# A change to a kernel

A Trainium2 kernel in raw Bass. Each change is traced through the code before it is run; then its result is given, and at the end why.

## The inputs

From the reference program:

~~~python
kernel_name = 'mk_vit_tower_d1_tok_img256_r4_f797e7'
~~~

The reference program's inputs, by name, type and shape:

~~~text
x: float32 [64, 1, 96, 96]
L0_tok_conv_w: float32 [4, 1, 2, 2]
L0_tok_conv_b: float32 [4]
L0_tok_wq: float32 [64, 64]
L0_tok_bq: float32 [64]
L0_tok_wk: float32 [64, 64]
L0_tok_bk: float32 [64]
L0_tok_wv: float32 [64, 64]
L0_tok_bv: float32 [64]
L0_tok_wo: float32 [64, 64]
L0_tok_bo: float32 [64]
L0_attn_nu_log: float32 [64]
L0_attn_theta_log: float32 [64]
L0_attn_gamma_log: float32 [64]
L0_attn_B_re: float32 [64, 64]
L0_attn_B_im: float32 [64, 64]
L0_attn_C_re: float32 [64, 64]
L0_attn_C_im: float32 [64, 64]
L0_ffn_ln1_w: float32 [64]
L0_ffn_ln2_w: float32 [64]
L0_ffn_wq: float32 [64, 64]
L0_ffn_wk: float32 [32, 64]
L0_ffn_wv: float32 [32, 64]
L0_ffn_wo: float32 [64, 64]
L0_ffn_router_w: float32 [8, 64]
L0_ffn_w1: float32 [8, 170, 64]
L0_ffn_w2: float32 [8, 64, 170]
L0_ffn_w3: float32 [8, 170, 64]
~~~

## The kernel

This version passes the check below. Parts that the changes do not touch are left out, as marked.

~~~python
import numpy as np
from contextlib import ExitStack
import concourse.bass as bass
from concourse import mybir
D = 64
S = 144
IMAGES = 64
SIDE = 96
PAIRS = 4
GROUPS = IMAGES // (2 * PAIRS)
ROUNDS = GROUPS // 2
W = PAIRS * S
HW = W // 2
HS = S // 2
QA = 128
QB = S - QA
BANDS = SIDE // 8
CH = 4
NH, NKV, HD = 4, 2, 16
HP = 32
NE, HID = 8, 170
UT = 128 // NE
TILES = -(-HID // UT)
EH = TILES * 128
CHUNKS = 3
CW = 2 * W // CHUNKS
QW = CW // 2
TC = 96
NTC = W // TC
C_ID, C_AVG, C_CEN, C_HM, C_ROPE, C_PRI, C_NEG = 0, 128, 256, 384, 392, 680, 688
C_DUP = C_NEG + S
C_END = C_DUP + 256
def constants():
# ... lines 34 to 44 left out
    c[:, C_ROPE:C_ROPE + S] = np.tile(np.cos(emb).T, (8, 1))
    c[:, C_ROPE + S:C_ROPE + 2 * S] = np.tile(np.sin(emb).T, (8, 1))
# ... lines 47 to 58 left out
NR = 14
(R_WQ, R_WK, R_WO, R_CRE, R_CIM, R_WQ2, R_WK2, R_WV2, R_WO2, R_WO3, R_RT, R_BRE, R_BIM, R_WV) = range(NR)
NV = 9
V_BQ, V_BK, V_BV, V_BO, V_NU, V_TH, V_GA, V_L1, V_L2 = range(NV)
V_CW, V_CB = NV, NV + 4 * CH
V_END = V_CB + CH
def lay_out(a):
# ... lines 66 to 84 left out
    for k, n in enumerate(("tok_bq", "tok_bk", "tok_bv", "tok_bo", "attn_nu_log", "attn_theta_log", "attn_gamma_log",
                           "ffn_ln1_w", "ffn_ln2_w")):
        v[:, k] = np.tile(a["L0_" + n], 2)
# ... lines 88 to 96 left out
def vit_tower(nc, x, small, vectors, up1, up3, down, consts, experts, out):
    fp32, bf16, f32r = mybir.dt.float32, mybir.dt.bfloat16, mybir.dt.float32r
    ALU, ACT, AX = mybir.AluOpType, mybir.ActivationFunctionType, mybir.AxisListType
    PI = float(np.pi)
    ctx = ExitStack()
    with ctx:
        def sb(name, shape, dt=fp32):
            return ctx.enter_context(nc.sbuf_tensor(name, shape, dt))
        class Count:
            def __init__(self, name, per):
                self.sem, self.per = ctx.enter_context(nc.semaphore(name)), per
            def at(self, r, n, st=0):
                return r * (2 * self.per) + st * self.per + n
        def one(name):
            return ctx.enter_context(nc.semaphore(name))
        cst = sb("cst", [128, C_END])
        ident = cst[:, C_ID:C_ID + 128]
# ... lines 114 to 119 left out
        wt = sb("wt", [128, NR - 1, 128])
# ... lines 121 to 136 left out
        rot_cos, rot_sin = sb("rot_cos", [128, S]), sb("rot_sin", [128, S])
        decay = sb("decay", [128, W])
        def both(name, shape, dt=fp32):
            return [sb(f"{name}{st}", shape, dt) for st in range(2)]
        NT = 2 * NTC
        HH = 5
        img = both("img", [TC, 768])
        y = both("y", [TC, CH, 192])
        t4 = both("t4", [128, 4, W])
        km = both("km", [128, 8, W])
# ... lines 147 to 152 left out
        k2 = both("k2", [128, W])
        vt = both("vt", [128, 2 * PAIRS, 128])
        pt = both("pt", [128, 4 * QA])
        ex = both("ex", [128, 2, 3, 4])
        rl, re, rk, rs1, rs2, rt = (both(n, [TC, NT, NE]) for n in ("rl", "re", "rk", "rs1", "rs2", "rt"))
        rm = both("rm", [TC, 6, NT])
        wtok = both("wtok", [TC, NT, 40])
        ot = both("ot", [TC, NTC, 128])
        wrow = both("wrow", [128, 2 * W], f32r)
        xs = both("xs", [128, 2 * W], f32r)
        sg = sb("sg", [128, 2, CW])
        tg = sb("tg", [128, 3, CW])
        hh = sb("hh", [128, HH, CW])
        wbs = sb("wbs", [128, 2, CW])
        zin = [t[:, 0:2] for t in km]
        z = [t[:, 2:4] for t in km]
        ab = [t[:, 4:6] for t in km]
        xn = [t[:, 6] for t in km]
        xf = [t[:, 7] for t in km]
        qf = [t[:, 2] for t in km]
# ... lines 173 to 177 left out
        pw = [(t[:, 0, 0:4 * QA], t[:, 3, 0:4 * QA]) for t in t4]
        qt = [t[:, 1, 0:4 * QA] for t in t4]
        on = [t[:, 2, 0:2 * S] for t in t4]
        kmf = [t[:, :, :].rearrange("q h w -> q (h w)") for t in km]
        up = [kmf[0][:, 0:EH], kmf[0][:, EH:2 * EH]]
        raw = kmf[1][:, 0:3 * 128].rearrange("q (a b) -> q a b", a=3)
        rot_t = kmf[1][:, 3 * 128:3 * 128 + S]
        sel_raw = kmf[1][:, 4 * 128 + S:5 * 128 + S]
        PS = ctx.enter_context(nc.psum_tensor("PS", [128, 8, 512], fp32))
# ... lines 187 to 194 left out
        s_q, s_k, s_v, s_qe, s_ke, s_ve = (Count(n, c) for n, c in (
            ("s_q", 1), ("s_k", 1), ("s_v", 1), ("s_qe", 1), ("s_ke", 2), ("s_ve", 1)))
        U1 = 2 * PAIRS
        (s_s1, s_m1, s_e1, s_i1, s_n1, s_t1, s_pt1, s_o1) = (
            Count(n, U1) for n in ("s_s1", "s_m1", "s_e1", "s_i1", "s_n1", "s_t1", "s_pt1", "s_o1"))
        s_h1 = Count("s_h1", PAIRS)
        norms = [{k: Count(f"s_{k}{n}", 1) for k in ("cen", "sq", "var", "ln", "inv", "rs", "nx")} for n in range(4)]
        s_b, s_rm, s_ra, s_sc = Count("s_b", 2), Count("s_rm", 4), Count("s_ra", 2), Count("s_sc", 2)
        s_rb, s_rc, s_y, s_h2 = Count("s_rb", 4), Count("s_rc", 2), Count("s_y", 1), Count("s_h2", 1)
        s_q2, s_k2, s_rp, s_rq, s_km = Count("s_q2", 1), Count("s_k2", 1), Count("s_rp", 4), Count("s_rq", 2), Count("s_km", 4)
        s_kd = Count("s_kd", 4)
        s_v2, s_v2e = Count("s_v2", 1), Count("s_v2e", 1)
        KINDS = 3
        U2 = PAIRS * KINDS
# ... lines 209 to 213 left out
        TOPK = 18
# ... lines 215 to 217 left out
        N = 2 * CHUNKS * TILES
# ... lines 219 to 222 left out
        def halves(st, k):
            return PS[:, 4 * st + k:4 * st + k + 2, 0:HW]
        def quads(ap):
            return ap.rearrange("q (a i s) -> q a i s", a=2, s=S)
        def psum_quads(st, k):
            return halves(st, k).rearrange("q a (i s) -> q a i s", s=S)
        def conv_rows(st, c):
            o = (c % 2) * S
            return PS[:, 4 * st + c // 2, o:o + S].rearrange("q (k i b) -> q k i b", k=3, i=PAIRS)
        def tokens(st, c):
            return xf[st].rearrange("q (i c b k) -> q c k i b", i=PAIRS, c=CH, k=3)[:, c]
        def first(ap):
            return ap.rearrange("q (i s) -> q i s", s=S)[:, :, 0:QA]
        def pair_up(ap):
            return ap.rearrange("q (a w) -> q a w", a=2)
        def per_token(t):
            return t.unsqueeze(1).unsqueeze(1).broadcast_to([128, 2, 2, S])
        def part(t, a):
            return t[:, a * HW:(a + 1) * HW]
        def last_kind(w):
            return 0 <= w < 2 * U2 and w // 2 % KINDS == KINDS - 1
        EARLY = 9
        WROW = 20
        LAG = 3
        WB = 8
        def on_pool(n):
            return n % 3 == 2
        def hidden(r, n):
            if on_pool(n):
                return s_hp.sem, s_hp.at(r, (n + 1) // 3)
            return s_hd.sem, s_hd.at(r, n + 1 - (n + 1) // 3)
# ... lines 254 to 260 left out
            def load(r, st):
                for p in range(2):
                    sp.dma_start(img[st][48 * p:48 * p + 48, :],
                                 xv[bass.ds(r * (2 * PAIRS * BANDS) + st * PAIRS * BANDS + p * half_rows, PAIRS * BANDS), :]
                                 ).then_inc(s_img[st], 16)
            def store(r, st):
                for p in range(2):
                    sp.dma_start(ov[bass.ds(r * (2 * W) + st * W + p * half_tok, W), :].rearrange("(c r) d -> r c d", r=TC),
                                 ot[st][:, :, 64 * p:64 * p + 64]).then_inc(s_out[st], 16)
# ... lines 270 to 295 left out
        def _(pool):
            nc.gpsimd.memset(eps[:, 0:1], 1e-5).then_inc(s_pset, 1)
            nc.gpsimd.memset(eps[:, 1:2], 1e-6).then_inc(s_pset, 1)
            for st in range(2):
                nc.gpsimd.memset(kbd[st][:, :, :, :], 0.0).then_inc(s_pk, 1)
            for st in range(2):
                nc.gpsimd.memset(ot[st][:, :, :], 0.0).then_inc(s_out[st], 1)
                nc.gpsimd.memset(wtok[st][:, :, :], 0.0).then_inc(s_pset, 1)
                nc.gpsimd.memset(wrow[st][:, :].bitcast(fp32), 0.0).then_inc(s_pset, 1)
            with pool.Fori(0, ROUNDS) as r:
                for st in range(2):
                    t = t4[st]
                    pool.wait_ge(s_rm.sem, s_rm.at(r, 2, st))
                    nc.gpsimd.tensor_tensor(zin[st][:, 0], t[:, 0], t[:, 1], ALU.add).then_inc(s_ra.sem, 1)
                    pool.wait_ge(s_rm.sem, s_rm.at(r, 4, st))
                    nc.gpsimd.tensor_tensor(zin[st][:, 1], t[:, 2], t[:, 3], ALU.subtract).then_inc(s_ra.sem, 1)
                for st in range(2):
                    t = t4[st]
                    pool.wait_ge(s_rb.sem, s_rb.at(r, 2, st))
                    nc.gpsimd.tensor_tensor(ab[st][:, 0], t[:, 0], t[:, 1], ALU.subtract).then_inc(s_rc.sem, 1)
                    pool.wait_ge(s_rb.sem, s_rb.at(r, 4, st))
                    nc.gpsimd.tensor_tensor(ab[st][:, 1], t[:, 2], t[:, 3], ALU.add).then_inc(s_rc.sem, 1)
                for n, dst in enumerate((q2, k2)):
                    for st in range(2):
                        t = t4[st]
                        pool.wait_ge(s_rp.sem, r * 8 + 4 * n + 2 * st + 2)
                        nc.gpsimd.tensor_tensor(dst[st][:, :], t[:, 2 * n], t[:, 2 * n + 1], ALU.add).then_inc(s_rq.sem, 1)
                hm = cst[:, C_HM:C_HM + 8].unsqueeze(1).unsqueeze(3).broadcast_to([128, PAIRS, 8, QB])
                for st in range(2):
                    pool.wait_ge(s_rq.sem, r * 4 + 2 + st + 1)
                    q = q2[st][:, :].rearrange("q (i s) -> q i s", s=S)[:, :, QA:].unsqueeze(2).broadcast_to([128, PAIRS, 8, QB])
                    nc.gpsimd.tensor_tensor(qt[st].rearrange("q (i h s) -> q i h s", i=PAIRS, h=8), q, hm, ALU.mult).then_inc(s_qt.sem, 1)
                for st in range(2):
                    pool.wait_ge(s_h3.sem, s_h3.at(r, 2 * PAIRS))
                    nc.gpsimd.tensor_tensor(h2[st][:, :], h2[st][:, :], h3[st][:, :], ALU.add).then_inc(s_h23.sem, 1)
                for n in range(2, N, 3):
                    c = n // TILES
                    pool.wait_ge(s_wbe.sem, s_wbe.at(r, c + 1))
                    pool.wait_ge(s_tg.sem, s_tg.at(r, n + 1))
                    if n >= HH:
                        pool.wait_ge(s_yo.sem, s_yo.at(r, n - HH + 1))
                    nc.gpsimd.tensor_tensor(hh[:, n % HH], tg[:, n % 3], wbs[:, c % 2], ALU.mult).then_inc(s_hp.sem, 1)
        @block.scalar
        def _(act):
            A = nc.scalar.activation
            chain = [0]
            def link(ins):
                chain[0] += 1
                ins.then_inc(s_ach, 1)
                act.wait_ge(s_ach, chain[0])
            def tap0(r, k):
                st, c = k // CH, k % CH
                if c == 0:
                    act.wait_ge(s_img[st], r * 32 + 32)
                A(y[st][:, c, :].rearrange("q (i j) -> q i j", i=4),
                  img[st][:, :].rearrange("q (i a j b) -> q i a j b", i=4, a=2, b=2)[:, :, 0, :, 0], ACT.Identity,
                  bias=cb[:, c:c + 1], scale=cw[:, 4 * c:4 * c + 1]).then_inc(s_cv0.sem, 1)
# ... lines 353 to 370 left out
            with act.Fori(0, ROUNDS) as r:
# ... lines 372 to 382 left out
                def attn1_exp(w):
                    st, u = w % 2, w // 2
                    b, p, e = PS[0:HS, 4 * st + u % 2], pw[st][u % 2], ex[st][0:HS, u % 2]
                    act.wait_ge(s_m1.sem, s_m1.at(r, w + 1))
                    if w >= 4:
                        act.wait_ge(s_t1.sem, s_t1.at(r, w - 3))
                        act.wait_ge(s_i1.sem, s_i1.at(r, w - 3))
                    for p_ in range(2):
                        t = slice(p_ * S, (p_ + 1) * S)
                        last = A(p[0:HS, t], b[:, t], ACT.Exp, bias=e[:, 0, p_:p_ + 1], accum_out=e[:, 1, p_:p_ + 1])
                    last.then_inc(s_e1.sem, 1)
                def attn1_out(w):
                    st = w % 2
                    act.wait_ge(s_t1.sem, s_t1.at(r, w + 1))
                    if w >= 2:
                        act.wait_ge(s_o1.sem, s_o1.at(r, w - 1))
                    A(pt[st][0:HS, 0:2 * S], PS[0:HS, 4 * st + 2, 0:2 * S], ACT.Copy).then_inc(s_pt1.sem, 1)
# ... lines 400 to 405 left out
                def norm(n, e):
# ... lines 407 to 414 left out
                    for st in range(2):
# ... lines 416 to 418 left out
                        if n == 1:
                            A(sq[st], rstd[st], ACT.Exp, scale=-1.0).then_inc(s["inv"].sem, 1)
                        A(rstd[st], rstd[st], ACT.Exp, scale=-0.5).then_inc(s["rs"].sem, 1)
                norm(0, 0)
                norm(1, 0)
                s = norms[2]
                for st in range(2):
                    act.wait_ge(s["sq"].sem, s["sq"].at(r, 1, st))
                    A(rms[st], sq[st], ACT.Ln, bias=eps[:, 1:2]).then_inc(s["ln"].sem, 1)
                    act.wait_ge(s["ln"].sem, s["ln"].at(r, 1, st))
                    A(rms[st], rms[st], ACT.Exp, scale=-0.5).then_inc(s["rs"].sem, 1)
                for st in range(2):
                    act.wait_ge(s_v2.sem, s_v2.at(r, 1, st))
                    A(vt[st][:, 0:PAIRS, :].rearrange("q i e -> q (i e)"), PS[:, 4 * st, :], ACT.Copy)
                    A(vt[st][0:QB, PAIRS:, :].rearrange("q i e -> q (i e)"), PS[0:QB, 4 * st + 1, :],
                      ACT.Copy).then_inc(s_v2e.sem, 1)
                for hf in range(2):
                    for st in range(2):
                        act.wait_ge(s_rq.sem, r * 4 + 2 + st + 1)
                        for h in (NH * hf, NH * hf + 1):
                            A(first(km[st][:, h]), first(k2[st][:, :]), ACT.Copy, scale=cst[:, C_HM + h:C_HM + h + 1]).then_inc(s_km.sem, 1)
                def attn2_exp(w):
                    st, u = w % 2, w // 2
                    b, p, e = PS[:, 4 * st + u % 2], pw[st][u % 2], ex[st][:, u % 2]
                    act.wait_ge(s_m2.sem, s_m2.at(r, w + 1))
                    if w >= 4:
                        act.wait_ge(s_t2.sem, s_t2.at(r, w - 3))
                        act.wait_ge(s_i2.sem, s_i2.at(r, w - 3))
                    if u % KINDS < 2:
                        for h in range(NH):
                            t = slice(h * QA, (h + 1) * QA)
                            last = A(p[:, t], b[:, t], ACT.Exp, bias=e[:, 0, h:h + 1], accum_out=e[:, 1, h:h + 1])
                    else:
                        last = A(p[:, 0:S], b[:, 0:S], ACT.Exp, bias=e[:, 0, 0:1], accum_out=e[:, 1, 0:1])
                    last.then_inc(s_e2.sem, 1)
                def attn2_out(w):
                    st, u = w % 2, w // 2
                    act.wait_ge(s_t2.sem, s_t2.at(r, w + 1))
                    if w >= 2:
                        act.wait_ge(s_o2.sem, s_o2.at(r, w - 1))
                    b = PS[:, 4 * st + 2]
                    if u % KINDS < 2:
                        A(pt[st][:, :], b, ACT.Copy).then_inc(s_pt2.sem, 1)
                    else:
                        A(pt[st][:, 0:QA], b[:, 0:QA], ACT.Copy)
                        A(pt[st][0:QB, QA:2 * QA], b[0:QB, QA:2 * QA], ACT.Copy).then_inc(s_pt2.sem, 1)
# ... lines 465 to 477 left out
                def weights_high(st, q):
                    act.wait_ge(s_wt.sem, s_wt.at(r, q + 1, st))
                    A(wrow[st][0:40, q * CW:(q + 1) * CW], PS[0:40, 5 if st else 4 + q, 0:CW], ACT.Copy).then_inc(s_wh.sem, 1)
                def weights_out(c):
                    act.wait_ge(s_wb.sem, s_wb.at(r, c + 1))
                    if c >= 2:
                        for n in (TILES * (c - 1) - 1, TILES * (c - 1) - 2, TILES * (c - 1) - 3):
                            act.wait_ge(*hidden(r, n))
                    A(wbs[:, c % 2], PS[:, 4, 0:CW], ACT.Copy).then_inc(s_wbe.sem, 1)
                def silu(n):
                    act.wait_ge(s_g.sem, s_g.at(r, n + 1))
                    if n >= 2:
                        act.wait_ge(s_tg.sem, s_tg.at(r, n - 1))
                    A(sg[:, n % 2], PS[:, n % 2, 0:CW], ACT.Silu).then_inc(s_sg.sem, 1)
# ... lines 492 to 512 left out
        def _(dve):
            V = nc.vector
            chain = [0]
            def link(ins):
                chain[0] += 1
                ins.then_inc(s_dch, 1)
                dve.wait_ge(s_dch, chain[0])
            def tap(r, k):
                st, t, c = k // (3 * CH), 1 + k % (3 * CH) // CH, k % CH
                if t == 1:
                    dve.wait_ge(s_cv0.sem, s_cv0.at(r, c + 1, st))
                else:
                    dve.wait_ge(s_cv.sem, s_cv.at(r, CH * (t - 2) + c + 1, st))
                iv = img[st][:, :].rearrange("q (i a j b) -> q i a j b", i=4, a=2, b=2)
                yc = y[st][:, c, :].rearrange("q (i j) -> q i j", i=4)
                V.scalar_tensor_tensor(out=yc, in0=iv[:, :, t // 2, :, t % 2], scalar=cw[:, 4 * c + t:4 * c + t + 1],
                                       in1=yc, op0=ALU.mult, op1=ALU.add).then_inc(s_cv.sem, 1)
# ... lines 530 to 582 left out
            with dve.Fori(0, ROUNDS) as r:
# ... lines 584 to 592 left out
                def attn1_max(w):
                    st, u = w % 2, w // 2
                    dve.wait_ge(s_s1.sem, s_s1.at(r, w + 1))
                    if w >= 4:
                        dve.wait_ge(s_e1.sem, s_e1.at(r, w - 3))
                    V.tensor_reduce(ex[st][0:HS, u % 2, 0, 0:2], PS[0:HS, 4 * st + u % 2, 0:2 * S].rearrange("q (p t) -> q p t", p=2),
                                    AX.X, ALU.max, negate=True).then_inc(s_m1.sem, 1)
                def attn1_weights(w):
                    st, u = w % 2, w // 2
                    e = ex[st][0:HS, u % 2]
                    v = pw[st][u % 2][0:HS, 0:2 * S].rearrange("q (p t) -> q p t", p=2)
                    dve.wait_ge(s_e1.sem, s_e1.at(r, w + 1))
                    V.reciprocal(e[:, 2, 0:2], e[:, 1, 0:2]).then_inc(s_i1.sem, 1)
                    dve.wait_ge(s_i1.sem, s_i1.at(r, w + 1))
                    V.tensor_tensor(v, v, e[:, 2, 0:2].unsqueeze(2).broadcast_to([HS, 2, S]), ALU.mult).then_inc(s_n1.sem, 1)
                def attn1_close(w):
                    st, i = w % 2, w // 4
                    dve.wait_ge(s_o1.sem, s_o1.at(r, w + 1))
                    V.tensor_scalar(h1[st][:, i * S:(i + 1) * S], PS[:, 4 * st + 3, 0:S], bvo[:, 0:1], None, ALU.add).then_inc(s_h1.sem, 1)
                attn1_max(0)
                attn1_max(1)
                for w in range(2 * U1 + 2):
                    if w < 2 * U1:
                        attn1_weights(w)
                    if w >= 2 and (w - 2) // 2 % 2:
                        attn1_close(w - 2)
                    if w + 2 < 2 * U1:
                        attn1_max(w + 2)
                def scale(n, dst):
                    s = norms[n]
                    for st in range(2):
                        dve.wait_ge(s["rs"].sem, s["rs"].at(r, 1, st))
                        src = halves(st, 0) if n < 2 else pair_up(h3[st][:, :])
                        V.tensor_tensor(pair_up(dst[st]), src, pair_up(rstd[st]), ALU.mult).then_inc(s["nx"].sem, 1)
                scale(0, xn)
                for st in range(2):
                    dve.wait_ge(s_b.sem, s_b.at(r, 2, st))
                    re_in, im_in = psum_quads(st, 0), psum_quads(st, 2)
                    for k, (v, c) in enumerate(((re_in, rot_cos), (im_in, rot_sin), (im_in, rot_cos), (re_in, rot_sin))):
                        V.tensor_tensor(quads(t4[st][:, k]), v, per_token(c[:, :]), ALU.mult).then_inc(s_rm.sem, 1)
                for st in range(2):
                    for k in range(2):
                        dve.wait_ge(s_ra.sem, s_ra.at(r, k + 1, st))
                        V.tensor_tensor_scan(z[st][:, k], decay[:, :], zin[st][:, k], 0.0, ALU.mult, ALU.add).then_inc(s_sc.sem, 1)
                    for k, (j, c) in enumerate(((0, rot_cos), (1, rot_sin), (0, rot_sin), (1, rot_cos))):
                        dve.wait_ge(s_sc.sem, s_sc.at(r, 2, st))
                        V.tensor_tensor(quads(t4[st][:, k]), quads(z[st][:, j]), per_token(c[:, :]), ALU.mult).then_inc(s_rb.sem, 1)
                for st in range(2):
                    dve.wait_ge(s_y.sem, s_y.at(r, 1, st))
                    V.tensor_tensor(pair_up(h2[st][:, :]), pair_up(h1[st][:, :]), halves(st, 0), ALU.add).then_inc(s_h2.sem, 1)
                for st in range(2):
                    s = norms[1]
# ... lines 645 to 653 left out
                for n, s in enumerate((s_q2, s_k2)):
                    for st in range(2):
                        dve.wait_ge(s.sem, s.at(r, 1, st))
                        for j, c in enumerate((rope_cos, rope_sin)):
                            V.tensor_tensor(quads(t4[st][:, 2 * n + j]), psum_quads(st, 2 * j), per_token(c), ALU.mult).then_inc(s_rp.sem, 1)
                for hf in range(2):
                    for st in range(2):
                        dve.wait_ge(s_rq.sem, r * 4 + 2 + st + 1)
                        for h in (NH * hf + 2, NH * hf + 3):
                            V.tensor_scalar(first(km[st][:, h]), first(k2[st][:, :]), cst[:, C_HM + h:C_HM + h + 1], None,
                                            ALU.mult).then_inc(s_kd.sem, 1)
                def attn2_max(w):
                    st, u = w % 2, w // 2
                    b, e = PS[:, 4 * st + u % 2], ex[st][:, u % 2]
                    dve.wait_ge(s_s2.sem, s_s2.at(r, w + 1))
                    if w >= 4:
                        dve.wait_ge(s_e2.sem, s_e2.at(r, w - 3))
                    if u % KINDS < 2:
                        V.tensor_reduce(e[:, 0, :], b.rearrange("q (h t) -> q h t", h=NH), AX.X, ALU.max, negate=True).then_inc(s_m2.sem, 1)
                    else:
                        V.tensor_reduce(e[:, 0, 0:1], b[:, 0:S], AX.X, ALU.max, negate=True).then_inc(s_m2.sem, 1)
                def attn2_weights(w):
                    st, u = w % 2, w // 2
                    p, e = pw[st][u % 2], ex[st][:, u % 2]
                    n = NH if u % KINDS < 2 else 1
                    dve.wait_ge(s_e2.sem, s_e2.at(r, w + 1))
                    V.reciprocal(e[:, 2, 0:n], e[:, 1, 0:n]).then_inc(s_i2.sem, 1)
                    dve.wait_ge(s_i2.sem, s_i2.at(r, w + 1))
                    if n > 1:
                        v = p.rearrange("q (h t) -> q h t", h=NH)
                        V.tensor_tensor(v, v, e[:, 2, :].unsqueeze(2).broadcast_to([128, NH, QA]), ALU.mult).then_inc(s_n2.sem, 1)
                    else:
                        V.tensor_scalar(p[:, 0:S], p[:, 0:S], e[:, 2, 0:1], None, ALU.mult).then_inc(s_n2.sem, 1)
                def attn2_values(w):
                    st, i = w % 2, w // 2 // KINDS
                    n = 2 * i + st
                    dve.wait_ge(s_o2.sem, s_o2.at(r, w + 1))
                    if i >= 1:
                        dve.wait_ge(s_at.sem, s_at.at(r, n - 1))
                    V.tensor_copy(on[st], PS[:, 4 * st + 3, 0:2 * S]).then_inc(s_on.sem, 1)
                def residual(w):
                    st, i = w % 2, w // 2 // KINDS
                    dve.wait_ge(s_at.sem, s_at.at(r, 2 * i + st + 1))
                    t = slice(i * S, (i + 1) * S)
                    V.tensor_tensor(h3[st][:, t], xl[st][:, t], PS[:, 4 * st + 3, 2 * S:3 * S], ALU.add).then_inc(s_h3.sem, 1)
                attn2_max(0)
                attn2_max(1)
                for w in range(2 * U2 + 3):
                    if w < 2 * U2:
                        attn2_weights(w)
                    if last_kind(w - 3):
                        residual(w - 3)
                    if w + 2 < 2 * U2:
                        attn2_max(w + 2)
                    if last_kind(w - 2):
                        attn2_values(w - 2)
                scale(3, flat)
                full = [TC, NT, NE]
                pri = cst[0:TC, C_PRI:C_PRI + NE].unsqueeze(1).broadcast_to(full)
                def route(st, j):
                    def wide(k):
                        return rm[st][:, k, :].unsqueeze(2).broadcast_to(full)
                    def before(st, j):
                        if j <= 2:
                            return r * 2 * TOPK + 2 * st + j
                        return r * 2 * TOPK + st * (TOPK - 2) + j + 2
# ... lines 720 to 779 left out
                def weights_low(st, q):
                    dve.wait_ge(s_wh.sem, s_wh.at(r, q + 1, st))
                    low = wrow[st][32:40, q * CW:(q + 1) * CW]
                    V.tensor_tensor(low, PS[32:40, 5 if st else 4 + q, 0:CW], low.bitcast(fp32), ALU.subtract).then_inc(s_wl.sem, 1)
                def finish(c):
                    st, q = c // CHUNKS, c % CHUNKS
                    t = slice(q * QW, (q + 1) * QW)
                    dve.wait_ge(s_yo.sem, s_yo.at(r, TILES * (c + 1)))
                    if c == 0:
                        dve.wait_ge(s_h23.sem, s_h23.at(r, 2))
                    V.tensor_tensor(h2[st][:, t], h2[st][:, t], PS[:, 6 + c % 2, 0:QW], ALU.add).then_inc(s_h4.sem, 1)
                def gate(n):
                    dve.wait_ge(s_sg.sem, s_sg.at(r, n + 1))
                    dve.wait_ge(s_u.sem, s_u.at(r, n + 1))
                    if n >= 3:
                        dve.wait_ge(*hidden(r, n - 3))
                    V.tensor_tensor(tg[:, n % 3], sg[:, n % 2], PS[:, 2 + n % 2, 0:CW], ALU.mult).then_inc(s_tg.sem, 1)
                def weigh(n):
                    c = n // TILES
                    dve.wait_ge(s_tg.sem, s_tg.at(r, n + 1))
                    dve.wait_ge(s_wbe.sem, s_wbe.at(r, c + 1))
                    if n >= HH:
                        dve.wait_ge(s_yo.sem, s_yo.at(r, n - HH + 1))
                    V.tensor_tensor(hh[:, n % HH], tg[:, n % 3], wbs[:, c % 2], ALU.mult).then_inc(s_hd.sem, 1)
# ... lines 804 to 823 left out
        def _(pe):
# ... lines 825 to 838 left out
            def product(st, k, w, src, sem):
                for a in range(2):
                    last = mm(PS[:, 4 * st + k + a, 0:HW], w, part(src, a), start=True, stop=True)
                if sem is not None:
                    last.then_inc(sem.sem, 1)
            with pe.Fori(0, ROUNDS) as r:
# ... lines 845 to 856 left out
                    pe.wait_ge(x_.sem, x_.at(r, CH))
                    product(st, 2, wt[:, R_WQ, :], xf[st], s_q)
                    product(st, 0, wt[:, R_WK, :], xf[st], s_k)
                for st in range(2):
                    pe.wait_ge(s_qe.sem, s_qe.at(r, 1, st))
                    for n in range(2 * PAIRS):
                        last = mm(PS[0:HS, 4 * st + 2 + n // 4, (n % 4) * 128:(n % 4 + 1) * 128], xf[st][:, n * HS:(n + 1) * HS],
                                  wvo[:, :], start=True, stop=True)
                    last.then_inc(s_v.sem, 1)
                def score1(w):
                    st, u = w % 2, w // 2
                    if u == 0:
                        pe.wait_ge(s_ke.sem, s_ke.at(r, 2, st))
                    if u >= 2:
                        pe.wait_ge(s_e1.sem, s_e1.at(r, w - 3))
                    mm(PS[0:HS, 4 * st + u % 2, 0:2 * S], qf[st][:, u * HS:(u + 1) * HS],
                       kbd[st][:, u // 2].rearrange("q p t -> q (p t)"), start=True, stop=True).then_inc(s_s1.sem, 1)
                def turn1(w):
                    st, u = w % 2, w // 2
                    if u == 0:
                        pe.wait_ge(s_ve.sem, s_ve.at(r, 1, st))
                    pe.wait_ge(s_n1.sem, s_n1.at(r, w + 1))
                    if w >= 2:
                        pe.wait_ge(s_pt1.sem, s_pt1.at(r, w - 1))
                    for k in range(4):
                        last = nc.tensor.transpose(PS[0:HS, 4 * st + 2, k * HS:(k + 1) * HS],
                                                   pw[st][u % 2][0:HS, k * HS:(k + 1) * HS], ident[0:HS, 0:HS])
                    last.then_inc(s_t1.sem, 1)
                def value1(w):
                    st, u = w % 2, w // 2
                    i, j = u // 2, u % 2
                    pe.wait_ge(s_pt1.sem, s_pt1.at(r, w + 1))
                    if j == 0 and i >= 1:
                        pe.wait_ge(s_h1.sem, s_h1.at(r, 2 * (i - 1) + st + 1))
                    for th in range(2):
                        for p in range(2):
                            k = 2 * p + th
                            last = mm(PS[64 * p:64 * p + 64, 4 * st + 3, j * HS:(j + 1) * HS], vt[st][0:HS, 2 * i + th, 64 * p:64 * p + 64],
                                      pt[st][0:HS, k * HS:(k + 1) * HS], start=(th == 0), stop=(th == 1))
                    last.then_inc(s_o1.sem, 1)
                for w in range(4):
                    score1(w)
                for w in range(2 * U1 + 1):
                    if w < 2 * U1:
                        turn1(w)
                    if w + 4 < 2 * U1:
                        score1(w + 4)
                    if w >= 1:
                        value1(w - 1)
                def centred(n, src, ready):
                    for st in range(2):
                        pe.wait_ge(ready.sem, ready.at(r, 2 * PAIRS - 1 + st) if n == 0 else ready.at(r, 1, st))
                        product(st, 0, centre, src[st][:, :], norms[n]["cen"])
                def var(n):
                    s = norms[n]
                    for st in range(2):
                        pe.wait_ge(s["sq"].sem, s["sq"].at(r, 1, st))
                        product(st, 2, avg, sq[st], s["var"])
# ... lines 915 to 918 left out
                    product(st, 0, wt[:, R_BRE, :], xn[st], s_b)
                    product(st, 2, wt[:, R_BIM, :], xn[st], s_b)
                for st in range(2):
                    pe.wait_ge(s_rc.sem, s_rc.at(r, 2, st))
                    for a in range(2):
                        mm(PS[:, 4 * st + a, 0:HW], wt[:, R_CRE, :], part(ab[st][:, 0], a), start=True, stop=False)
                        last = mm(PS[:, 4 * st + a, 0:HW], wt[:, R_CIM, :], part(ab[st][:, 1], a), start=False, stop=True)
                    last.then_inc(s_y.sem, 1)
                centred(1, h2, s_h2)
                var(1)
# ... lines 929 to 932 left out
                for st in range(2):
                    pe.wait_ge(s_rp.sem, r * 8 + 2 * st + 2)
                    product(st, 0, wt[:, R_WK2, :], xr[st], None)
                    product(st, 2, k_rot[:, :], xr[st], s_k2)
                for st in range(2):
                    pe.wait_ge(s_rp.sem, r * 8 + 4 + 2 * st + 2)
                    for n, (t0, t1) in enumerate(((0, QA), (QA, S))):
                        for i in range(PAIRS):
# ... lines 941 to 943 left out
                def score2(w):
                    st, u = w % 2, w // 2
                    i, kind = u // KINDS, u % KINDS
                    b = PS[:, 4 * st + u % 2]
                    if u == 0:
                        pe.wait_ge(s_v2e.sem, s_v2e.at(r, 1, st))
                    if u < 2:
                        pe.wait_ge(s_km.sem, s_km.at(r, 2 * (2 * u + st) + 2))
                        pe.wait_ge(s_kd.sem, s_kd.at(r, 2 * (2 * u + st) + 2))
                    if u >= 2:
                        pe.wait_ge(s_e2.sem, s_e2.at(r, w - 3))
                    if u == 2:
                        pe.wait_ge(s_qt.sem, s_qt.at(r, 1, st))
                    if kind < 2:
                        mm(b, q2[st][:, i * S:i * S + QA], km[st][:, NH * kind:NH * (kind + 1), i * S:i * S + QA], start=True, stop=False)
                        mm(b, ident_b[:, :], neg_b[:, 0:QA].unsqueeze(1).broadcast_to([128, NH, QA]), start=False,
                           stop=True).then_inc(s_s2.sem, 1)
                    else:
                        mm(b[:, 0:S], qt[st][:, i * QA:(i + 1) * QA], k2[st][:, i * S:(i + 1) * S], start=True, stop=False)
                        mm(b[:, QA:S], ident_b[:, :], neg_b[:, QA:S], start=False, stop=True).then_inc(s_s2.sem, 1)
                def turn2(w):
                    st, u = w % 2, w // 2
                    b, p = PS[:, 4 * st + 2], pw[st][u % 2]
                    pe.wait_ge(s_n2.sem, s_n2.at(r, w + 1))
                    if w >= 2:
                        pe.wait_ge(s_pt2.sem, s_pt2.at(r, w - 1))
                    if u % KINDS < 2:
                        for h in range(NH):
                            last = nc.tensor.transpose(b[:, h * QA:(h + 1) * QA], p[:, h * QA:(h + 1) * QA], ident)
                    else:
                        nc.tensor.transpose(b[:, 0:QA], p[:, 0:QA], ident)
                        last = nc.tensor.transpose(b[0:QB, QA:2 * QA], p[:, QA:S], ident)
                    last.then_inc(s_t2.sem, 1)
                def value2(w):
                    st, u = w % 2, w // 2
                    i, kind = u // KINDS, u % KINDS
                    b = PS[:, 4 * st + 3, 0:2 * S].rearrange("q (r s) -> q r s", r=2)
                    pe.wait_ge(s_pt2.sem, s_pt2.at(r, w + 1))
                    if kind == 0 and i >= 1:
                        pe.wait_ge(s_h3.sem, s_h3.at(r, 2 * (i - 1) + st + 1))
                    for p in range(2):
                        for kv in range(NKV):
                            e = slice(64 * p + HP * kv, 64 * p + HP * kv + HP)
                            if kind == p:
                                last = mm(b[e, :, 0:QA], vt[st][:, i, e], pt[st][:, 2 * QA * kv:2 * QA * (kv + 1)], start=True, stop=True)
                            elif kind == 2:
                                o = 2 * QB * (2 * p + kv)
                                mm(b[e, :, QA:S], vt[st][:, i, e], pt[st][:, o:o + 2 * QB], start=True, stop=False)
                                last = mm(b[e, :, QA:S], vt[st][0:QB, PAIRS + i, e], pt[st][0:QB, QA + o:QA + o + 2 * QB],
                                          start=False, stop=True)
                    last.then_inc(s_o2.sem, 1)
                def project2(w):
                    st, i = w % 2, w // 2 // KINDS
                    pe.wait_ge(s_on.sem, s_on.at(r, 2 * i + st + 1))
                    for j, k in enumerate((R_WO2, R_WO3)):
                        last = mm(PS[:, 4 * st + 3, 2 * S:3 * S], wt[:, k, :], on[st][:, j * S:(j + 1) * S], start=(j == 0),
                                  stop=(j == 1))
                    last.then_inc(s_at.sem, 1)
                for w in range(4):
                    score2(w)
                for w in range(2 * U2 + 2):
                    if w < 2 * U2:
                        turn2(w)
                    if w + 4 < 2 * U2:
                        score2(w + 4)
                    if 1 <= w <= 2 * U2:
                        value2(w - 1)
                    if last_kind(w - 2):
                        project2(w - 2)
                var(3)
                for st in range(2):
                    pe.wait_ge(norms[3]["nx"].sem, norms[3]["nx"].at(r, 1, st))
# ... lines 1016 to 1024 left out
                def weights_rows(st, q):
                    pe.wait_ge(s_wk.sem, s_wk.at(r, 2, st))
                    if st and q:
                        pe.wait_ge(s_wl.sem, s_wl.at(r, q, st))
                    for p in range(2):
                        for c in range(2):
                            o = p * QW + c * TC
                            last = mm(PS[0:40, 5 if st else 4 + q, o:o + TC], wtok[st][:, (2 * q + c) * 2 + p, :],
                                      ident[0:TC, 0:TC], start=True, stop=True)
                    last.then_inc(s_wt.sem, 1)
                def broadcast(c):
                    st, q = c // CHUNKS, c % CHUNKS
                    pe.wait_ge(s_wl.sem, s_wl.at(r, q + 1, st))
                    if c:
                        pe.wait_ge(s_wbe.sem, s_wbe.at(r, c))
                    mm(PS[:, 4, 0:CW], sel[:, :], wrow[st][:, q * CW:(q + 1) * CW], start=True, stop=True).then_inc(s_wb.sem, 1)
                def first_products(n):
                    c, k = n // TILES, n % TILES
# ... lines 1043 to 1047 left out
                    mm(g, w1h[:, e], xs[st][:, t], start=True, stop=False)
                    mm(g, w1l[:, e], xs[st][:, t], start=False, stop=True).then_inc(s_g.sem, 1)
                    if n >= 2:
                        pe.wait_ge(s_tg.sem, s_tg.at(r, n - 1))
                    mm(u, w3h[:, e], xs[st][:, t], start=True, stop=False)
                    mm(u, w3l[:, e], xs[st][:, t], start=False, stop=True).then_inc(s_u.sem, 1)
                def second_products(n):
                    c, k = n // TILES, n % TILES
                    pe.wait_ge(*hidden(r, n))
                    if k == 0 and c >= 2:
                        pe.wait_ge(s_h4.sem, s_h4.at(r, c - 1))
                    for p in range(2):
                        last = mm(PS[64 * p:64 * p + 64, 6 + c % 2, 0:QW], w2t[:, k, :], hh[:, n % HH, p * QW:(p + 1) * QW],
                                  start=(k == 0), stop=(k == TILES - 1))
                    last.then_inc(s_yo.sem, 1)
# ... lines 1063 to 1085 left out
_INS = ["x", "L0_tok_conv_w", "L0_tok_conv_b", "L0_tok_wq", "L0_tok_bq", "L0_tok_wk", "L0_tok_bk", "L0_tok_wv", "L0_tok_bv",
# ... lines 1087 to 1089 left out
def kernel(**inputs):
# ... lines 1091 to 1099 left out
    for name, a in [("x", inputs["x"]), *packed, ("consts", c), ("experts", s)]:
        a = _np.ascontiguousarray(a)
        arrays[f"in_{name}_dram"] = a
        args.append(nc.dram_tensor(f"in_{name}_dram", a.shape, _mybir.dt.from_np(a.dtype), kind="ExternalInput").ap())
    args.append(nc.dram_tensor("out_0_dram", (IMAGES, S, D), _mybir.dt.float32, kind="ExternalOutput").ap())
# ... lines 1105 to 1108 left out
~~~

## The check

Each version is built for the chip and then run in the instruction-level simulator with its race detector on. The run must end, and the outputs must be finite and agree with the reference within bounds. A version can fail by a data race, a semaphore race, a deadlock, NaN or inf, wrong values, a read of memory that it has not written, or a refusal by the build. The simulator fills memory that was never written with NaN and refuses most reads of bytes that still belong to an earlier tile.

## Change 1, to the kernel above

~~~diff
--- before.py
+++ after.py
@@ -166,7 +166,6 @@
         wbs = sb("wbs", [128, 2, CW])
         zin = [t[:, 0:2] for t in km]
         z = [t[:, 2:4] for t in km]
-        ab = [t[:, 4:6] for t in km]
         xn = [t[:, 6] for t in km]
         xf = [t[:, 7] for t in km]
         qf = [t[:, 2] for t in km]
@@ -200,9 +199,10 @@
         s_h1 = Count("s_h1", PAIRS)
         norms = [{k: Count(f"s_{k}{n}", 1) for k in ("cen", "sq", "var", "ln", "inv", "rs", "nx")} for n in range(4)]
         s_b, s_rm, s_ra, s_sc = Count("s_b", 2), Count("s_rm", 4), Count("s_ra", 2), Count("s_sc", 2)
-        s_rb, s_rc, s_y, s_h2 = Count("s_rb", 4), Count("s_rc", 2), Count("s_y", 1), Count("s_h2", 1)
-        s_q2, s_k2, s_rp, s_rq, s_km = Count("s_q2", 1), Count("s_k2", 1), Count("s_rp", 4), Count("s_rq", 2), Count("s_km", 4)
-        s_kd = Count("s_kd", 4)
+        s_rb, s_rc, s_rd = Count("s_rb", 2), one("s_rc"), one("s_rd")
+        s_y, s_h2 = Count("s_y", 1), Count("s_h2", 1)
+        s_q2, s_k2, s_rp, s_rq, s_km = Count("s_q2", 1), Count("s_k2", 1), Count("s_rp", 4), Count("s_rq", 2), Count("s_km", 2)
+        s_kd = Count("s_kd", 6)
         s_v2, s_v2e = Count("s_v2", 1), Count("s_v2e", 1)
         KINDS = 3
         U2 = PAIRS * KINDS
@@ -309,12 +309,10 @@
                     nc.gpsimd.tensor_tensor(zin[st][:, 0], t[:, 0], t[:, 1], ALU.add).then_inc(s_ra.sem, 1)
                     pool.wait_ge(s_rm.sem, s_rm.at(r, 4, st))
                     nc.gpsimd.tensor_tensor(zin[st][:, 1], t[:, 2], t[:, 3], ALU.subtract).then_inc(s_ra.sem, 1)
-                for st in range(2):
-                    t = t4[st]
-                    pool.wait_ge(s_rb.sem, s_rb.at(r, 2, st))
-                    nc.gpsimd.tensor_tensor(ab[st][:, 0], t[:, 0], t[:, 1], ALU.subtract).then_inc(s_rc.sem, 1)
-                    pool.wait_ge(s_rb.sem, s_rb.at(r, 4, st))
-                    nc.gpsimd.tensor_tensor(ab[st][:, 1], t[:, 2], t[:, 3], ALU.add).then_inc(s_rc.sem, 1)
+                for n, (st, k, j, c) in enumerate(((0, 2, 0, rot_sin), (0, 3, 1, rot_cos), (1, 2, 0, rot_sin))):
+                    pool.wait_ge(s_sc.sem, s_sc.at(r, j + 1, st))
+                    pool.wait_ge(s_ra.sem, s_ra.at(r, 2, st))
+                    nc.gpsimd.tensor_tensor(quads(t4[st][:, k]), quads(z[st][:, j]), per_token(c[:, :]), ALU.mult).then_inc(s_rc, 1)
                 for n, dst in enumerate((q2, k2)):
                     for st in range(2):
                         t = t4[st]
@@ -435,8 +433,8 @@
                 for hf in range(2):
                     for st in range(2):
                         act.wait_ge(s_rq.sem, r * 4 + 2 + st + 1)
-                        for h in (NH * hf, NH * hf + 1):
-                            A(first(km[st][:, h]), first(k2[st][:, :]), ACT.Copy, scale=cst[:, C_HM + h:C_HM + h + 1]).then_inc(s_km.sem, 1)
+                        h = NH * hf
+                        A(first(km[st][:, h]), first(k2[st][:, :]), ACT.Copy, scale=cst[:, C_HM + h:C_HM + h + 1]).then_inc(s_km.sem, 1)
                 def attn2_exp(w):
                     st, u = w % 2, w // 2
                     b, p, e = PS[:, 4 * st + u % 2], pw[st][u % 2], ex[st][:, u % 2]
@@ -611,11 +609,11 @@
                     V.tensor_scalar(h1[st][:, i * S:(i + 1) * S], PS[:, 4 * st + 3, 0:S], bvo[:, 0:1], None, ALU.add).then_inc(s_h1.sem, 1)
                 attn1_max(0)
                 attn1_max(1)
-                for w in range(2 * U1 + 2):
+                for w in range(2 * U1 + 3):
                     if w < 2 * U1:
                         attn1_weights(w)
-                    if w >= 2 and (w - 2) // 2 % 2:
-                        attn1_close(w - 2)
+                    if w >= 3 and (w - 3) // 2 % 2:
+                        attn1_close(w - 3)
                     if w + 2 < 2 * U1:
                         attn1_max(w + 2)
                 def scale(n, dst):
@@ -634,9 +632,11 @@
                     for k in range(2):
                         dve.wait_ge(s_ra.sem, s_ra.at(r, k + 1, st))
                         V.tensor_tensor_scan(z[st][:, k], decay[:, :], zin[st][:, k], 0.0, ALU.mult, ALU.add).then_inc(s_sc.sem, 1)
-                    for k, (j, c) in enumerate(((0, rot_cos), (1, rot_sin), (0, rot_sin), (1, rot_cos))):
-                        dve.wait_ge(s_sc.sem, s_sc.at(r, 2, st))
-                        V.tensor_tensor(quads(t4[st][:, k]), quads(z[st][:, j]), per_token(c[:, :]), ALU.mult).then_inc(s_rb.sem, 1)
+                    dve.wait_ge(s_sc.sem, s_sc.at(r, 2, st))
+                    V.tensor_tensor(quads(t4[st][:, 0]), quads(z[st][:, 0]), per_token(rot_cos[:, :]), ALU.mult).then_inc(s_rb.sem, 1)
+                    V.scalar_tensor_tensor(out=quads(t4[st][:, 1]), in0=quads(z[st][:, 1]), scalar=-1.0, in1=per_token(rot_sin[:, :]),
+                                           op0=ALU.mult, op1=ALU.mult).then_inc(s_rb.sem, 1)
+                V.tensor_tensor(quads(t4[1][:, 3]), quads(z[1][:, 1]), per_token(rot_cos[:, :]), ALU.mult).then_inc(s_rd, 1)
                 for st in range(2):
                     dve.wait_ge(s_y.sem, s_y.at(r, 1, st))
                     V.tensor_tensor(pair_up(h2[st][:, :]), pair_up(h1[st][:, :]), halves(st, 0), ALU.add).then_inc(s_h2.sem, 1)
@@ -659,7 +659,7 @@
                 for hf in range(2):
                     for st in range(2):
                         dve.wait_ge(s_rq.sem, r * 4 + 2 + st + 1)
-                        for h in (NH * hf + 2, NH * hf + 3):
+                        for h in range(NH * hf + 1, NH * hf + NH):
                             V.tensor_scalar(first(km[st][:, h]), first(k2[st][:, :]), cst[:, C_HM + h:C_HM + h + 1], None,
                                             ALU.mult).then_inc(s_kd.sem, 1)
                 def attn2_max(w):
@@ -698,15 +698,15 @@
                     V.tensor_tensor(h3[st][:, t], xl[st][:, t], PS[:, 4 * st + 3, 2 * S:3 * S], ALU.add).then_inc(s_h3.sem, 1)
                 attn2_max(0)
                 attn2_max(1)
-                for w in range(2 * U2 + 3):
+                for w in range(2 * U2 + 4):
                     if w < 2 * U2:
                         attn2_weights(w)
-                    if last_kind(w - 3):
-                        residual(w - 3)
+                    if last_kind(w - 4):
+                        residual(w - 4)
                     if w + 2 < 2 * U2:
                         attn2_max(w + 2)
-                    if last_kind(w - 2):
-                        attn2_values(w - 2)
+                    if last_kind(w - 3):
+                        attn2_values(w - 3)
                 scale(3, flat)
                 full = [TC, NT, NE]
                 pri = cst[0:TC, C_PRI:C_PRI + NE].unsqueeze(1).broadcast_to(full)
@@ -857,7 +857,7 @@
                     pe.wait_ge(x_.sem, x_.at(r, CH))
                     product(st, 2, wt[:, R_WQ, :], xf[st], s_q)
                     product(st, 0, wt[:, R_WK, :], xf[st], s_k)
-                for st in range(2):
+                def values_in1(st):
                     pe.wait_ge(s_qe.sem, s_qe.at(r, 1, st))
                     for n in range(2 * PAIRS):
                         last = mm(PS[0:HS, 4 * st + 2 + n // 4, (n % 4) * 128:(n % 4 + 1) * 128], xf[st][:, n * HS:(n + 1) * HS],
@@ -894,15 +894,19 @@
                             last = mm(PS[64 * p:64 * p + 64, 4 * st + 3, j * HS:(j + 1) * HS], vt[st][0:HS, 2 * i + th, 64 * p:64 * p + 64],
                                       pt[st][0:HS, k * HS:(k + 1) * HS], start=(th == 0), stop=(th == 1))
                     last.then_inc(s_o1.sem, 1)
-                for w in range(4):
-                    score1(w)
-                for w in range(2 * U1 + 1):
+                values_in1(0)
+                score1(0)
+                score1(1)
+                values_in1(1)
+                score1(2)
+                score1(3)
+                for w in range(2 * U1 + 2):
                     if w < 2 * U1:
                         turn1(w)
                     if w + 4 < 2 * U1:
                         score1(w + 4)
-                    if w >= 1:
-                        value1(w - 1)
+                    if w >= 2:
+                        value1(w - 2)
                 def centred(n, src, ready):
                     for st in range(2):
                         pe.wait_ge(ready.sem, ready.at(r, 2 * PAIRS - 1 + st) if n == 0 else ready.at(r, 1, st))
@@ -919,10 +923,16 @@
                     product(st, 0, wt[:, R_BRE, :], xn[st], s_b)
                     product(st, 2, wt[:, R_BIM, :], xn[st], s_b)
                 for st in range(2):
-                    pe.wait_ge(s_rc.sem, s_rc.at(r, 2, st))
-                    for a in range(2):
-                        mm(PS[:, 4 * st + a, 0:HW], wt[:, R_CRE, :], part(ab[st][:, 0], a), start=True, stop=False)
-                        last = mm(PS[:, 4 * st + a, 0:HW], wt[:, R_CIM, :], part(ab[st][:, 1], a), start=False, stop=True)
+                    for k in range(4):
+                        if k < 2:
+                            pe.wait_ge(s_rb.sem, s_rb.at(r, k + 1, st))
+                        elif st == 1 and k == 3:
+                            pe.wait_ge(s_rd, r + 1)
+                        else:
+                            pe.wait_ge(s_rc, r * 3 + 2 * st + k - 1)
+                        for a in range(2):
+                            last = mm(PS[:, 4 * st + a, 0:HW], wt[:, R_CRE if k < 2 else R_CIM, :], part(t4[st][:, k], a),
+                                      start=(k == 0), stop=(k == 3))
                     last.then_inc(s_y.sem, 1)
                 centred(1, h2, s_h2)
                 var(1)
@@ -948,8 +958,8 @@
                     if u == 0:
                         pe.wait_ge(s_v2e.sem, s_v2e.at(r, 1, st))
                     if u < 2:
-                        pe.wait_ge(s_km.sem, s_km.at(r, 2 * (2 * u + st) + 2))
-                        pe.wait_ge(s_kd.sem, s_kd.at(r, 2 * (2 * u + st) + 2))
+                        pe.wait_ge(s_km.sem, s_km.at(r, 2 * u + st + 1))
+                        pe.wait_ge(s_kd.sem, s_kd.at(r, 3 * (2 * u + st + 1)))
                     if u >= 2:
                         pe.wait_ge(s_e2.sem, s_e2.at(r, w - 3))
                     if u == 2:
@@ -1001,15 +1011,15 @@
                     last.then_inc(s_at.sem, 1)
                 for w in range(4):
                     score2(w)
-                for w in range(2 * U2 + 2):
+                for w in range(2 * U2 + 3):
                     if w < 2 * U2:
                         turn2(w)
                     if w + 4 < 2 * U2:
                         score2(w + 4)
-                    if 1 <= w <= 2 * U2:
-                        value2(w - 1)
-                    if last_kind(w - 2):
-                        project2(w - 2)
+                    if 2 <= w < 2 * U2 + 2:
+                        value2(w - 2)
+                    if last_kind(w - 3):
+                        project2(w - 3)
                 var(3)
                 for st in range(2):
                     pe.wait_ge(norms[3]["nx"].sem, norms[3]["nx"].at(r, 1, st))
@@ -1029,8 +1039,8 @@
                     for p in range(2):
                         for c in range(2):
                             o = p * QW + c * TC
-                            last = mm(PS[0:40, 5 if st else 4 + q, o:o + TC], wtok[st][:, (2 * q + c) * 2 + p, :],
-                                      ident[0:TC, 0:TC], start=True, stop=True)
+                            last = nc.tensor.transpose(PS[0:40, 5 if st else 4 + q, o:o + TC], wtok[st][:, (2 * q + c) * 2 + p, :],
+                                                       ident[0:TC, 0:TC])
                     last.then_inc(s_wt.sem, 1)
                 def broadcast(c):
                     st, q = c // CHUNKS, c % CHUNKS
~~~

### Trace

1. Hunks in order.
   - `ab` (km planes 4:6) is removed.
   - Counts: `s_rb` per 2, `s_rc` and `s_rd` plain, `s_km` per 2, `s_kd` per 6.
   - Pool: the two `ab` combines go; three rotation products into `t4[st][:, 2]` and `t4[0][:, 3]` arrive.
   - ACT: km planes 0 and 4 only.
   - DVE: `attn1_close` lags by 3; rotation writes planes 0 and 1 (plane 1 negated), plus `t4[1][:, 3]`; km planes 1-3 and 5-7; `residual` lags by 4 and `attn2_values` by 3.
   - PE: `values_in1` is split around the first scores; `value1` lags by 2; the C product reads four t4 planes; `score2` has new wait counts; `value2` lags by 2 and `project2` by 3; `weights_rows` uses transposes.

2. Counts of the rotation. `s_rb.at(r,n,st)` is 4r+2st+n, and DVE adds 2 per st. `s_rc` gets 3 per round. PE waits for 3r+1 and 3r+2 at st 0, then 3r+3 at st 1, k=2. These match the Pool order (0,2), (0,3), (1,2). `s_rd` gets 1 per round and PE waits for r+1. Each has one incrementing engine. The counts hold at r=0, r=1 and r=3.

3. Does Pool overwrite a t4 plane still in use? The old contents of planes 2 and 3 were read by Pool's own subtract, and `pool.wait_ge(s_ra.sem, s_ra.at(r, 2, st))` waits for it. The DVE writes of those planes were met through `s_rm` at 4. The z reads wait for `s_sc` at j+1, with plane 0 scanned first. DVE has waited for `s_ra` at 2 before it writes planes 0, 1 and 3. That closes it.

4. Does PE overwrite banks that DVE still reads? Banks 4st and 4st+1 held `re_in`. Those reads raised `s_rm`, Pool followed with `s_ra`, and DVE waited for that before its first `s_rb`. PE starts at `s_rb` 1. The chain is complete.

5. Values of the C product. CRE takes z0·cos + (−z1·sin); CIM takes z0·sin + z1·cos. This equals the removed subtract and add. `start=(k == 0)` and `stop=(k == 3)` apply per bank for a=0 and a=1, in different banks, so neither start clears the other's bits. The slices are [128, 288] fp32 in both forms.

6. Are the operands legal? Pool touches SBUF only. The new `scalar_tensor_tensor` has free dims 2, 2, 144. The Trainium skill's Vector operand page gives three-dimensional patterns to the tensor-tensor layout without immediates; it does not give this instruction's limit. The t4 and z planes are contiguous and both repeat dims of `per_token` have step 0, so all three fold to 4 by 144. Some doubt stays with the builder.

7. Who next writes t4 and z? `h2` waits for `s_y`, raised by the last C matmul. The rope products wait for `s_q2`, later on PE. The km planes over z wait for `s_rq`, later again. These orders hold.

8. km heads. ACT adds 1 per (hf, st), four per round; PE waits for 2u+st+1. DVE adds 3 per (hf, st), twelve per round; PE waits for 3, 6, 9, 12. ACT writes planes 0 and 4, DVE the other six. All eight are written before their scores.

9. First attention, new lag. PE trip 2: `turn1(2)`, `score1(6)`, `value1(0)`. `attn1_out(2)` waits for `s_o1` 1, issued in that same trip. Middle: `value1(4)` at trip 6 waits for `s_h1` 1, which is `attn1_close(2)`, at DVE trip 5; that needs `value1(2)` from PE trip 4. Last: PE trips 16 and 17 give `value1(14)` and `value1(15)`; DVE trip 18 gives `attn1_close(15)`. No cycle appears, and pt is still guarded by `s_o1`.

10. Second attention. `value2(6)` at PE trip 8 waits for `residual(4)`, at DVE trip 8, which needs `project2(4)` at PE trip 7. That needs `attn2_values(4)` at DVE trip 7, which needs `value2(4)` at PE trip 6. The last trips: PE 25 gives `value2(23)`, PE 26 `project2(23)`; DVE 26 `attn2_values(23)`, DVE 27 `residual(23)`. Bank 4st+3 is reused only after `s_h3`, and `on` only after `s_at`. This part closes.

11. `weights_rows`: input [96, 40], output [40, 96], identity [96, 96], all fp32. The transpose equals the former identity product, and nothing accumulates. Closed.

12. The split of `values_in1`. Before, both trips of the loop ran `pe.wait_ge(s_qe.sem, s_qe.at(r, 1, st))` ahead of every score. Now PE runs `values_in1(0)`, `score1(0)`, `score1(1)`, and only then `values_in1(1)`. At r=0 the `s_qe` wait met so far is 1, for st 0; value 2, for st 1, is awaited afterwards.

13. What does `score1(1)` read? w=1 gives st=1, u=0: `qf[st][:, u * HS:(u + 1) * HS]`, hence km[1] plane 2, and kbd[1]. Its only wait is `s_ke.sem, s_ke.at(r, 2, st)`, value 4. The query evacuation for st 1, signalled by `s_qe`, is not among its waits. Does `s_ke` imply `s_qe`? It would if one in-order engine wrote qf before kbd. The evacuations stand in omitted lines. With qf on one engine and kbd on the other, nothing orders the qf[1] write with this read, since the wait that did so was moved behind it.

14. Does anything else printed cover it? `product(st, 2, ..., s_q)` precedes the `s_k` product, but that orders only the PSUM writes, not their copies into km and kbd. `score1(0)` is covered by `values_in1(0)`. `score1(3)` comes after `values_in1(1)`. Only `score1(1)` is exposed, in all four rounds.

15. Weighing. The rotation, the lags, the head split and the transposes hold. The open item is the read of qf[1] by `score1(1)`, whose printed wait names the key semaphore only. It would be met early in round 0, before the rotation. The forecast is a data race on qf[1], with a sizeable chance of a pass if one engine makes both evacuations in order. The fold of the `scalar_tensor_tensor` pattern is a smaller risk.

Verdict before the run: it fails with a data race (chance of passing: 46 in 100).

### Result

The version was refused by the build.

~~~text
AssertionError: scalar_tensor_tensor: in1 lowers to [[144, 128], [0, 2], [0, 2], [1, 144]], which has 3 free dimensions of more than one element; the compiler back end takes at most two besides the partition dimension (contiguous dimensions merge: slice or rearrange the operand so that they do, or issue one scalar_tensor_tensor per outer index) (the compiler back end: "ScalarTensorTensor instruction requires 2D or 3D inputs")
  line 1115, in kernel: vit_tower(nc, *args)
  line 510, in vit_tower: @block.vector
  line 637, in _: V.scalar_tensor_tensor(out=quads(t4[st][:, 1]), in0=quads(z[st][:, 1]), scalar=-1.0, in1=per_token(rot_sin[:, :]),
~~~

## Why change 1 failed

Another version passed the same check. Against the failing version (the hunks that bear on the fault; 3 others are left out):

~~~diff
--- before.py
+++ after.py
@@ -224,6 +224,8 @@
             return PS[:, 4 * st + k:4 * st + k + 2, 0:HW]
         def quads(ap):
             return ap.rearrange("q (a i s) -> q a i s", a=2, s=S)
+        def pairs(ap):
+            return ap.rearrange("q (i s) -> q i s", s=S)
         def psum_quads(st, k):
             return halves(st, k).rearrange("q a (i s) -> q a i s", s=S)
         def conv_rows(st, c):
@@ -634,7 +636,8 @@
                         V.tensor_tensor_scan(z[st][:, k], decay[:, :], zin[st][:, k], 0.0, ALU.mult, ALU.add).then_inc(s_sc.sem, 1)
                     dve.wait_ge(s_sc.sem, s_sc.at(r, 2, st))
                     V.tensor_tensor(quads(t4[st][:, 0]), quads(z[st][:, 0]), per_token(rot_cos[:, :]), ALU.mult).then_inc(s_rb.sem, 1)
-                    V.scalar_tensor_tensor(out=quads(t4[st][:, 1]), in0=quads(z[st][:, 1]), scalar=-1.0, in1=per_token(rot_sin[:, :]),
+                    V.scalar_tensor_tensor(out=pairs(t4[st][:, 1]), in0=pairs(z[st][:, 1]), scalar=-1.0,
+                                           in1=rot_sin[:, :].unsqueeze(1).broadcast_to([128, PAIRS, S]),
                                            op0=ALU.mult, op1=ALU.mult).then_inc(s_rb.sem, 1)
                 V.tensor_tensor(quads(t4[1][:, 3]), quads(z[1][:, 1]), per_token(rot_cos[:, :]), ALU.mult).then_inc(s_rd, 1)
                 for st in range(2):
@@ -866,6 +869,7 @@
                 def score1(w):
                     st, u = w % 2, w // 2
                     if u == 0:
+                        pe.wait_ge(s_qe.sem, s_qe.at(r, 1, st))
                         pe.wait_ge(s_ke.sem, s_ke.at(r, 2, st))
                     if u >= 2:
                         pe.wait_ge(s_e1.sem, s_e1.at(r, w - 3))
~~~

The build stops at the new `V.scalar_tensor_tensor`, on its operand `in1=per_token(rot_sin[:, :])`. `per_token` unsqueezes twice and broadcasts to `[128, 2, 2, S]`. The message prints the result as `[[144, 128], [0, 2], [0, 2], [1, 144]]`. After the partition entry there are three free dimensions with counts 2, 2 and 144, and the message allows two for this instruction.

The other operands are not what it names. `quads(t4[st][:, 1])` and `quads(z[st][:, 1])` cover 576 contiguous elements, so by the message's merging rule they reduce. The two step-0 entries of `in1` stayed separate in the printed lowering.

The neighbouring `V.tensor_tensor` calls use the same `per_token` operand and stand in the passing version. The limit that decides the case comes from the message and is stated for `scalar_tensor_tensor`.

The repair adds `pairs` and gives `in1` as `rot_sin[:, :].unsqueeze(1).broadcast_to([128, PAIRS, S])`, with free counts 4 and 144. `pairs` views the output and `in0` the same way. The product is unchanged: each of the 4 images of a pair row is multiplied by -1.0 and then by the same 144 values. This is a cure, since the operand now fits the instruction.

The trace in hindsight. Step 6 reached the right instruction and drew a false conclusion about its operand, though it left some doubt with the builder. It said that "both repeat dims of `per_token` have step 0, so all three fold to 4 by 144". The fold of two step-0 dimensions was assumed without a line to support it. `broadcast_to([128, 2, 2, S])` prints three free dimensions, and the edit moved that operand from `tensor_tensor` to `scalar_tensor_tensor`. The step noted that this instruction's limit was not given, yet step 15 ranked the matter as smaller than the race. Its statement that the rotation holds is therefore false for the build, and its forecast named the wrong kind of failure.

The race of steps 12 to 14 was never reached, because no program was built. Its reasoning matches the printed lines: `score1(1)` waits for `s_ke` alone before reading `qf[1]`. The passing version does not have that gap: at `u == 0` it adds `pe.wait_ge(s_qe.sem, s_qe.at(r, 1, st))`. Whether the failing version would have raced is not run. Its `s_ke` and `s_qe` values of 4 and 2, and the lag counts in steps 9 and 10, recount correctly.

To carry over. When an edit moves a twice-broadcast operand from `tensor_tensor` to `scalar_tensor_tensor`, count its free dimensions against the limit of two, and do not count two step-0 dimensions as one unless the view itself is written with one.
